# A change to a kernel

A Trainium2 kernel in raw Bass. Each change is traced through the code before it is run; then its result is given, and at the end why.

## The inputs

The reference program's inputs, by name, type and shape:

~~~text
x: float32 [1024, 512]
src: int32 [16384]
dst: int32 [16384]
L0_gnn_Wq: float32 [512, 512]
L0_gnn_bq: float32 [512]
L0_gnn_Wk: float32 [512, 512]
L0_gnn_bk: float32 [512]
L0_gnn_Wv: float32 [512, 512]
L0_gnn_bv: float32 [512]
L0_mix_W_in: float32 [512, 512]
L0_mix_b_in: float32 [512]
L0_mix_W_q: float32 [64, 4]
L0_mix_W_k: float32 [64, 4]
L0_mix_W_v: float32 [64, 64]
L0_mix_W_out: float32 [512, 512]
L0_mix_b_out: float32 [512]
L0_ffn_weight: float32 [512, 512]
L0_ffn_bias: float32 [512]
L1_gnn_Wq: float32 [2, 512, 512]
L1_gnn_bq: float32 [2, 512]
L1_gnn_Wk: float32 [2, 512, 512]
L1_gnn_Wv: float32 [2, 512, 512]
L1_gnn_Wo: float32 [2, 512, 512]
L1_gnn_bo: float32 [2, 512]
L1_gnn_W1: float32 [2, 256, 512]
L1_gnn_b1: float32 [2, 256]
L1_gnn_W2: float32 [2, 512, 256]
L1_gnn_b2: float32 [2, 512]
L1_gnn_g1: float32 [2, 512]
L1_gnn_beta1: float32 [2, 512]
L1_gnn_g2: float32 [2, 512]
L1_gnn_beta2: float32 [2, 512]
L1_gnn_ln_g: float32 [512]
L1_gnn_ln_b: float32 [512]
L1_mix_Wqkv: float32 [512, 1536]
L1_mix_Wout: float32 [512, 512]
L1_mix_bout: float32 [512]
L1_ffn_and_w1: float32 [160, 160]
L1_ffn_and_b1: float32 [160]
L1_ffn_and_w2: float32 [160, 160]
L1_ffn_and_b2: float32 [160]
L1_ffn_or_w1: float32 [160, 160]
L1_ffn_or_b1: float32 [160]
L1_ffn_or_w2: float32 [160, 160]
L1_ffn_or_b2: float32 [160]
L1_ffn_xor_w1: float32 [160, 160]
L1_ffn_xor_b1: float32 [160]
L1_ffn_xor_w2: float32 [160, 160]
L1_ffn_xor_b2: float32 [160]
~~~

## The kernel

This version passes the check below. Parts that the changes do not touch are left out, as marked.

~~~python
import numpy as np
import concourse.bass as bass
from concourse import mybir
from contextlib import ExitStack
N = 1024
D = 512
E = 16384
P = 128
TT = N // P
FC = D // P
EC = E // P
H = 8
DH = D // H
R = 4
L = 2
# ... lines 16 to 23 left out
GC = 4
SHIFT = EC
RING = GC
UNITS = H * TT
LAG = 4
LAG0 = 2
# ... lines 30 to 56 stand in the diff
    ("b0", 0), ("kq", 0), ("q0", 0), ("qtr", 0), ("ekt", 0), ("q0", 1), ("kx", 0), ("qsT", 0)]
BETWEEN = [
    [("kxT", 0), ("v0", 0), ("xmT", 0)],
    [("kvT", 0), ("v0", 1)],
    [("mixM", 0), ("v0", 2)],
    [("v0", 3), ("mixout", 0)],
    [("mixout", 1), ("mixout", 2)],
    [("mixout", 3), ("q0", 2)],
    [("q0", 3)],
# ... lines 66 to 71 left out
def job_table():
    jobs = []
    def add(name, count, engines):
        for i in range(count):
            jobs.append(((name, i), engines[i % len(engines)]))
    A, V = "act", "dve"
    add("bounds", 1, [V])
    on_act = ("b0", "kq", "ekt", "kx", "qsT", "kxT", "kvT", "mixM")
    for job in BEFORE_COUNTS:
        jobs.append((job, A if job[0] in on_act else V))
    for t in range(TT):
        jobs.append((("counts", t), A))
        for job in BETWEEN[t]:
            jobs.append((job, A if job[0] in on_act else V))
    add("adjT", TT, [V, A])
    for n in range(TT + LAG0 + 1):
        if n == 7:
            add("wsum", 1, [V])
        if n < TT:
            jobs.append((("score0", n), V))
        if 0 <= n - LAG0 < TT:
            jobs.append((("turn0", n - LAG0), V))
        if n - LAG0 >= 1:
            jobs.append((("attn0", n - LAG0 - 1), V))
        if n == TT + LAG0 - 1:
            jobs.append((("xT1", 0), "dve_xT"))
    for job in AFTER_ATTN0:
        jobs.append((job, {"v1": A, "xT1": "dve_xT", "xT2": "dve_xT"}.get(job[0], V)))
    for job in AFTER_KEYS1:
        jobs.append((job, V))
    add("mixM1", 2, [V])
    jobs.extend([(("den", 3), V), (("gv0", 0), V)])
    add("zb", FC, [V])
    jobs.extend([(("gv0", 1), A), (("gv0", 2), V), (("gv0", 3), A)])
    add("mixout1", 4, [V])
    for l in range(L):
# ... lines 108 to 114 stand in the diff
        add(f"f{l}", FC, [V])
    add("gT", 4, [V])
    add("fT", 2, [V, A])
    add("hid", 2 * HG, [V, A])
    add("y", 2, [V, A])
    add("yT", 2, [V])
    return jobs
JOBS = job_table()
INDEX = {name: j for j, (name, _) in enumerate(JOBS)}
EVAC_COUNT = {}
_seen = {"act": 0, "dve": 0, "dve_xT": 0}
for _name, _engine in JOBS:
# ... lines 127 to 133 left out
for _l in range(L):
# ... lines 135 to 139 left out
SPLIT_WEIGHTS = ["v1", "k1", "q1", "gv0", "gq0", "gk0", "go0", "gq1", "gk1", "go1"]
# ... lines 141 to 144 left out
WEIGHTS += [("gq0", 1), ("gk0", 0), ("w120", 0), ("go0", 1), ("gq1", 1), ("gk1", 0), ("w121", 0), ("go1", 1)]
WSLOT = dict(WEIGHTS)
W_ROUND, W_BEFORE = {}, {}
for _s in range(WSLOTS):
    _names = [n for n, s in WEIGHTS if s == _s]
    for _i, _n in enumerate(_names):
        W_ROUND[_n], W_BEFORE[_n] = _i + 1, _names[_i - 1] if _i else None
def build(nc, a, out):
# ... lines 153 to 157 left out
    with ctx:
        def sb(name, shape, dt=fp32):
            return ctx.enter_context(nc.sbuf_tensor(name, shape, dt))
        def sem(name):
            return ctx.enter_context(nc.semaphore(name))
        X = sb("X", [P, TT, D])
        xn_at = nc.sbuf_base
        x_at = xn_at - 4 * TT * D
        XN = sb("XN", [P, TT, D])
        xt_at = nc.sbuf_base
        XT = sb("XT", [P, FC, N])
        qs_at = nc.sbuf_base
        QZ = sb("QZ", [P, 2, 2, N])
        QS = nc.alloc_sbuf_tensor_at("QS", [P, 2, 2, D], fp32r, offset=qs_at)
        ks_at = nc.sbuf_base
        KR = sb("KR", [P, 2, N])
        KS0 = nc.alloc_sbuf_tensor_at("KS0", [P, 2, N], fp32r, offset=ks_at)
        ag_at = nc.sbuf_base
        AG = sb("AG", [P, FC, N])
        mask_at = nc.sbuf_base
        MASK = sb("MASK", [P, TT, N])
        pt_at = nc.sbuf_base
        PT = sb("PT", [P, 12288])
        KS = [KS0, nc.alloc_sbuf_tensor_at("KS1", [P, 2, N], fp32r, offset=pt_at + 4 * 10240)]
        sm_at = nc.sbuf_base
        SM = sb("SM", [P, 2, N])
        w_at = nc.sbuf_base
        W = sb("W", [P, WSLOTS, FC * D])
        bc_at = nc.sbuf_base
        BC = sb("BC", [P, 2, D])
        ident = sb("ident", [P, P])
        ones_at = nc.sbuf_base
        ones = sb("ones", [P, P])
        QF = sb("QF", [P, D])
        cols = sb("cols", [P, NCOL])
        st = sb("st", [P, TT, 6])
        mv = sb("mv", [P, TT, 2])
        rstd = sb("rstd", [P, TT])
        nm = sb("nm", [P, 8])
        ls = sb("ls", [P, 2, 16])
# ... lines 198 to 203 stand in the diff
        ag, kr = flat(AG), flat(KR)
        iota = PT[:, 8192:8704].bitcast(fp16)
        dstrow = PT[:, 8704:8704 + RING * 64].bitcast(bf16).rearrange("p (r n) -> p r n", r=RING)
        idx_i = PT[:, 9216:9600].bitcast(i32)
        dst_f, src_f, drow_f = PT[:, 9600:9600 + EC + 3 * GC], PT[:, 9744:9744 + EC + 3 * GC], PT[:, 1024:1152]
        zeros = PT[:, 9888:10144].bitcast(bf16)
# ... lines 210 to 226 left out
        X0R, X0L = split_at("X0R", xt_at, [P, FC, N]), split_at("X0L", ag_at, [P, FC, N])
        Q0R, Q0L = split_at("Q0R", w_at + 4 * FC * D, [P, FC, N]), split_at("Q0L", qs_at, [P, FC, N])
        V0R, V0L = split_at("V0R", xn_at, [P, TT, D]), split_at("V0L", pt_at, [P, TT, D])
        P0R, P0L = ([split_at(f"P0{c}{n}", at + 4 * N * r, [P, TT, P]) for n, at in enumerate((pt_at + 4 * 10240, w_at + 4 * 2 * FC * D))]
                    for r, c in enumerate("RL"))
# ... lines 232 to 239 left out
        def split_part(name, shape):
            n = shape[1] * shape[2]
            o[0] += n
            return split_at(name, mask_at + 4 * (5 * N + o[0] - n), shape)
# ... lines 244 to 270 left out
        XTR, XTL = split_at("XTR", ag_at, [P, FC, N]), split_at("XTL", xt_at, [P, FC, N])
# ... lines 272 to 278 left out
        for l in range(L):
            ROUNDED.update({f"gq{l}": W2R, f"gk{l}": QHIGH, f"go{l}": W2R})
            REST.update({f"g{k}{l}": WL[WSLOT[f"g{k}{l}"]] for k in "qko"})
        M1R, M1L = QLOW, split_at("M1L", pt_at + 4 * 9216, [P, FC, D])
        SXR, AGR, AGL = split_at("SXR", x_at, [P, FC, N]), split_at("AGR", x_at, [P, FC, N]), split_at("AGL", ag_at, [P, FC, N])
        gv1_whole = PT[:, 0:FC * D].rearrange("p (k n) -> p k n", k=FC)
        Q1R, Q1L = split_at("Q1R", pt_at + 4 * 4096, [P, FC, N]), split_at("Q1L", pt_at, [P, FC, N])
        QT1 = PT[:, 0:4096].rearrange("p (c n) -> p c n", c=FC)
        PTr = PT[:, 0:8192].rearrange("p (b e s n) -> p b e s n", b=2, e=2, s=TT)
        SMs = [SM[:, 0, :], SM[:, 1, :], PT[:, 8192:9216], PT[:, 9216:10240]]
# ... lines 289 to 291 left out
        HT = PT[:, 0:HG * 2 * N].rearrange("p (g n) -> p g n", g=HG)
# ... lines 293 to 298 left out
        FT = nc.alloc_sbuf_tensor_at("FT", [P, 2 * N], fp32r, offset=qs_at + 4 * 2048)
# ... lines 300 to 315 left out
        psum_full, dve_evacuated, act_evacuated, xT_evacuated = (
            sem(n) for n in ("psum_full", "dve_evacuated", "act_evacuated", "xT_evacuated"))
        w_loaded = [sem(f"w_loaded{s}") for s in range(WSLOTS)]
        row_loaded = [sem(f"row_loaded{s}") for s in range(2)]
        x_loaded = [sem(f"x_loaded{j}") for j in range(4)]
        idx_loaded, cols_loaded, bd_loaded, nib_loaded, v1_loaded = (
            sem(n) for n in ("idx_loaded", "cols_loaded", "bd_loaded", "nib_loaded", "v1_loaded"))
        const_made, bd_cleared, blk_made, i16_made = (
            sem(n) for n in ("const_made", "bd_cleared", "blk_made", "i16_made"))
        pool_link, dve_link = sem("pool_link"), sem("dve_link")
        bounds_made, onehot_ready, onehot_used, mm_bounds = (
            sem(n) for n in ("bounds_made", "onehot_ready", "onehot_used", "minmax_made"))
        sums_made, bnd_made = sem("prefix_sums_made"), sem("bnd_made")
        state_moved, state_rounded, state_rest, state_whole, x_back, gv1_loaded = (
# ... lines 330 to 335 stand in the diff
        v_loaded, mixrows_loaded, ones_row_made, x_var, x_std, x_shift_made = (
            sem(n) for n in ("v_loaded", "mixrows_loaded", "ones_row_made", "x_var", "x_std", "x_shift_made"))
        wq_rounded, m_rounded, m0_split, wv_rounded, wv_split, x0_rounded, keys_normed = (
            sem(n) for n in ("wq_rounded", "m_rounded", "m0_split", "wv_rounded", "wv_split", "x0_rounded", "keys_normed"))
        counts_floored, logs_taken, mask_made = sem("counts_floored"), sem("logs_taken"), sem("mask_made")
        negm_made, masked0, probs0 = sem("negm_made"), sem("masked0"), sem("probs0")
        rows_normed, var_ready, std_ready = sem("rows_normed"), sem("var_ready"), sem("std_ready")
        keys_max_ready, keys_exp, queries_shifted, queries_exp, queries_normed = (
            sem(n) for n in ("keys_max_ready", "keys_exp", "queries_shifted", "queries_exp", "queries_normed"))
        x2_var, x2_std, x2_shift_made = (sem(n) for n in ("x2_var", "x2_std", "x2_shift_made"))
        wstat, wsign, wmean, ffn_row = sem("w_sums"), sem("w_signs"), sem("w_mean"), sem("ffn_row_used")
        kneg, kexp, x1_biased = sem("min_ready"), sem("elu_exp"), sem("x1_biased")
        probs, recips, bn_ready, state_ready, act_chunk_ready = (
            sem(n) for n in ("probs", "recips", "bn_ready", "state_ready", "act_chunk_ready"))
        q_rounded, q_split, k_rounded, sel_made = (sem(n) for n in ("q_rounded", "q_split", "k_rounded", "sel_made"))
        v0_rounded, q0_rounded, p0_rounded = (sem(n) for n in ("v0_rounded", "q0_rounded", "p0_rounded"))
        xT_rounded, w_rounded, w_split, x_spilled, ffn_made, ffn_added, z_inverted, z_spread_act, z_spread_dve = (
            sem(n) for n in ("xT_rounded", "w_rounded", "w_split", "x_spilled", "ffn_made", "ffn_added", "z_inverted", "z_spread_act", "z_spread_dve"))
        m1_rounded, q1_scaled_rounded, q1_scaled_split = (
            sem(n) for n in ("m1_rounded", "q1_scaled_rounded", "q1_scaled_split"))
        hid_ready, stored = sem("features_ready"), sem("stored")
        y_summed, mean_taken, y_squared = sem("y_summed"), sem("mean_taken"), sem("y_squared")
        shift_added, out_summed, nibbles_added, hid_cleared, w1_split, sum_ready = (
            sem(n) for n in ("shift_added", "out_summed", "nibbles_added", "hid_cleared", "w1_split", "sum_coefficients_ready"))
        slot_of = lambda name, i: psum[:, INDEX[(name, i)] % 4, :]
        def evacuated(name, i):
            engine = JOBS[INDEX[(name, i)]][1]
            return {"dve": dve_evacuated, "act": act_evacuated, "dve_xT": xT_evacuated}[engine], EVAC_COUNT[(name, i)]
        def own_p0(i):
            return 1 if i in (5, 7) else 0
        def full(eng, name, i):
            eng.wait_ge(psum_full, INDEX[(name, i)] + 1)
            return slot_of(name, i)
        def done(eng, name, i):
            eng.wait_ge(*evacuated(name, i))
# ... lines 371 to 375 left out
        def split_source(eng, name):
            if name == "v1":
                eng.wait_ge(v1_loaded, 16)
                return v1_whole
            w_ready(eng, name)
            return wtile(name)
        def w_ready(eng, name):
            eng.wait_ge(w_loaded[WSLOT[name]], 16 * W_ROUND[name])
        def row(name):
            return BC[:, ROWS.index(name) % 2, :]
# ... lines 386 to 397 stand in the diff
            "wqT": ("M", 1), "wkT": ("score0", TT - 1), "winT": ("attn0", TT - 1), "win": ("xmT", 0),
            "wout": ("mixM", 0), "ffn": ("ffn", 3), "k1": ("k1", 3), "q1": ("q1", 3),
            "wout1": ("mixout1", 3)}
        for l in range(L):
            LAST_USE.update({"gv0": ("gv0", 3), f"gq{l}": (f"q{l}g", H - 1), f"gk{l}": (f"k{l}g", H - 1),
                             f"go{l}": (f"wo{l}", 3), f"w12{l}": (f"f{l}", 3)})
        block = ctx.enter_context(nc.Block())
        @block.sync
        def _(sp):
            sp.dma_start(idx_i, a["idx"]).then_inc(idx_loaded, 16)
            def load_row(n):
                sp.dma_start(BC[:, n % 2, :], a["rows"][n:n + 1, :].broadcast_to([P, D])).then_inc(row_loaded[n % 2], 16)
            def load_weight(name):
                s = WSLOT[name]
                if W_BEFORE[name]:
                    sp.wait_ge(psum_full, INDEX[LAST_USE[W_BEFORE[name]]] + 1)
                if name.startswith("w12"):
                    l = int(name[-1])
                    sp.dma_start(W[:, s, :], a["w12"][l]).then_inc(w_loaded[s], 16)
                else:
                    sp.dma_start(wtile(name), a[name].rearrange("(k p) n -> p k n", p=P)).then_inc(w_loaded[s], 16)
            for name in ("wqT", "wkT"):
                load_weight(name)
            x_v = a["x"].rearrange("(t p) d -> p t d", p=P)
            for j in range(4):
                sp.dma_start(X[:, 2 * j:2 * j + 2, :], x_v[:, 2 * j:2 * j + 2, :]).then_inc(x_loaded[j], 16)
            load_weight("winT")
            sp.dma_start(bias_rows, a["brows"].unsqueeze(0).broadcast_to([P, 2, D])).then_inc(bias_rows_loaded, 16)
            sp.dma_start(wqn, a["wq"].rearrange("(c p) n -> p c n", p=P)).then_inc(wqn_loaded, 16)
            sp.dma_start(cols[:], a["cols"]).then_inc(cols_loaded, 16)
            sp.dma_start(wkn, a["wk"].rearrange("(c p) n -> p c n", p=P)).then_inc(wkn_loaded, 16)
            sp.dma_start(wv0, a["v0"].rearrange("(k p) n -> p k n", p=P)).then_inc(v_loaded, 16)
            sp.dma_start(QF[32:34, :], a["mixrows"]).then_inc(mixrows_loaded, 16)
            for name, _ in WEIGHTS[3:6]:
                load_weight(name)
            sp.wait_ge(psum_full, INDEX[("mixout", 3)] + 1)
            load_row(0)
            load_row(1)
            load_weight("k1")
            sp.dma_start(v1_whole, a["v1"].rearrange("(k p) n -> p k n", p=P)).then_inc(v1_loaded, 16)
            for name in ("q1", "wout1", "gv0", "gq0", "gk0"):
                load_weight(name)
            spill_v = a["spill"].rearrange("p (t d) -> p t d", t=TT)
            for j in range(4):
                done(sp, "mixout1", j)
# ... lines 443 to 454 stand in the diff
            sp.wait_ge(psum_full, INDEX[(f"wo{L - 1}", 3)] + 1)
            sp.dma_start(X[:], spill_v).then_inc(x_back, 16)
            sp.wait_ge(hid_cleared, 1)
            for at in range(0, P, 32):
                for r0, n, row0 in ((0, 2, 0), (44, 3, 2)):
                    sp.dma_start(W1s[at + row0:at + row0 + n, :].rearrange("r (k e) -> r k e", k=3),
                                 a["nw1"][:, r0:r0 + n, :].rearrange("k r e -> r k e")).then_inc(nib_loaded, 16)
                sp.dma_start(W1s[at + 5:at + 6, :], a["nb1"]).then_inc(nib_loaded, 16)
            for g in range(HG):
                for k in range(3):
                    h0, h1 = max(GU * g, GE * k), min(GU * (g + 1), GE * (k + 1))
                    if h0 < h1:
                        sp.dma_start(w2m[h0 - GU * g:h1 - GU * g, g, k:k + 1],
                                     a["nw2"][k:k + 1, h0 - GE * k:h1 - GE * k].rearrange("k e -> e k")).then_inc(nib_loaded, 16)
            sp.dma_start(b2bc, a["nb2"].broadcast_to([P, 3])).then_inc(nib_loaded, 16)
            sp.wait_ge(stored, 32)
        @block.gpsimd
        def _(pool):
# ... lines 473 to 489 left out
            nc.gpsimd.iota(iota, [[1, N]], base=0, channel_multiplier=0,
# ... lines 491 to 559 left out
            for l in range(L):
# ... lines 561 to 563 left out
                for j in range(H):
                    done(pool, f"q{l}g", j)
                    if j >= 2:
                        pool.wait_ge(psum_full, INDEX[(f"score{l}g", 8 * j - 9)] + 1)
# ... lines 568 to 570 left out
                pool.wait_ge(psum_full, INDEX[(f"q{l}g", H - 1)] + 1)
# ... lines 572 to 576 left out
                for n in range(H // 2 - 1):
                    done(pool, f"rsum_bc{l}g", n)
# ... lines 579 to 581 left out
            pool.wait_ge(psum_full, INDEX[(f"turn{L - 1}g", UNITS - 1)] + 1)
# ... lines 583 to 592 left out
            pool.wait_ge(psum_full, INDEX[(f"wo{L - 1}", 3)] + 1)
# ... lines 594 to 601 left out
        def _(act):
            def copy_out(dst, name, i, view=None):
# ... lines 604 to 609 left out
            def round_xT(n, j):
                src = full(act, f"xT{n}", j).rearrange("p (c n) -> p c n", c=FC)
                if n == 2:
                    act.wait_ge(psum_full, INDEX[("ffn", j)] + 1)
# ... lines 614 to 625 left out
            def read_bounds(t):
                act.wait_ge(bounds_made, 1)
                ranges.append((act.value_load(bnd_i[t:t + 1, 0:1], min_val=0, max_val=EC - 1),
# ... lines 629 to 649 left out
            copy_out(bcol, "b0", 0, lambda s: s[0:97, 0:1])
# ... lines 651 to 659 left out
            def round_query(i):
                src = full(act, "q0", i)
# ... lines 662 to 669 left out
            copy_out(ek, "ekt", 0, lambda s: s[:, 0:256].rearrange("p (t n) -> p t n", t=TT))
# ... lines 671 to 676 left out
            copy_out(qsT[0:32, :], "qsT", 0, lambda s: s[0:32, :])
# ... lines 678 to 681 left out
            for t in range(TT):
# ... lines 683 to 694 left out
                copy_out(MASK[:, t, :], "counts", t)
                for name, i in BETWEEN[t]:
                    if name == "kxT":
                        copy_out(kxT, "kxT", 0, four32)
                    elif name == "kvT":
                        copy_out(kvT, "kvT", 0, four32)
                    elif name == "mixM":
                        copy_out(mixM[0:32, :], "mixM", 0, lambda s: s[0:32, 0:D])
# ... lines 703 to 705 left out
                    elif name == "q0":
# ... lines 707 to 710 left out
            for n in range(TT + LAG0 + 1):
# ... lines 712 to 717 left out
                if 0 <= i < TT:
                    last_reader = {5: None, 6: 4, 7: 5}.get(i, i - 1 if i else None)
                    if last_reader is not None:
                        act.wait_ge(psum_full, INDEX[("attn0", last_reader)] + 1)
# ... lines 722 to 732 left out
            act.wait_ge(psum_full, INDEX[("score0", TT - 1)] + 1)
# ... lines 734 to 752 left out
            def copy_v1(j):
                copy_out(V1[:, 2 * j:2 * j + 2, :, 0:P], "v1", j, lambda s: s.rearrange("p (t c d) -> p t c d", t=2, c=FC))
# ... lines 755 to 765 left out
            act.wait_ge(psum_full, INDEX[("k1", 3)] + 1)
            round_weight(2)
            for j in range(4):
                if j == 3:
                    act.wait_ge(psum_full, INDEX[("q1", 3)] + 1)
# ... lines 771 to 773 left out
            act.wait_ge(psum_full, INDEX[("mixM1", 1)] + 1)
# ... lines 775 to 780 left out
            for j in range(FC):
                done(act, "zb", j)
                nc.scalar.activation(Q1R[:, j, :], QT1[:, j, :], ACT.Copy).then_inc(q1_scaled_rounded, 1)
                if j == 1:
                    copy_out(GV[:, 2:4, :], "gv0", 1, lambda s: s.rearrange("p (t d) -> p t d", t=2))
            act.wait_ge(psum_full, INDEX[("mixM1", 1)] + 1)
            round_weight(4)
            copy_out(GV[:, 6:8, :], "gv0", 3, lambda s: s.rearrange("p (t d) -> p t d", t=2))
            round_weight(5)
            for l in range(L):
# ... lines 791 to 797 left out
                for j in (1, 3) if l else ():
                    copy_out(GV[:, 2 * j:2 * j + 2, :], f"gv{l}", j, lambda s: s.rearrange("p (t d) -> p t d", t=2))
                    if j == 1:
                        round_weight(8)
                def exp_unit(n):
                    act.wait_ge(*evacuated(f"score{l}g", n))
                    pair, e, t = unit(n)
                    if n % 16 == 0 and n >= 32:
                        act.wait_ge(recips, H // 2 * l + pair - 1)
                    nc.scalar.activation(SMs[n % SMB], SMs[n % SMB], ACT.Exp, bias=nm[:, n % 8:n % 8 + 1], scale=-1.0,
                                         accum_out=ls[:, pair % 2, 2 * t + e:2 * t + e + 1]).then_inc(probs, 1)
                def exp_until(n):
# ... lines 810 to 816 stand in the diff
                        if n >= 2:
                            act.wait_ge(psum_full, INDEX[(f"score{l}g", 8 * n - 9)] + 1)
                        done(act, f"q{l}g", n)
                        nc.scalar.activation(QS[:, n % 2, 0, :], QF[:], ACT.Copy).then_inc(q_rounded, 1)
                    elif step == "k":
                        pair, hs = n // 2, slice(n % 2 * D, (n % 2 + 1) * D)
# ... lines 823 to 829 stand in the diff
                        exp_until(n - 1)
                        if n == 55:
# ... lines 832 to 838 stand in the diff
                            act.wait_ge(state_moved, 16)
                        copy_out(AG[:, n // 4, n % 4 * 256:(n % 4 + 1) * 256], f"agg{l}g", n, lambda s: s[:, 0:256])
                def bn_chunk(n, c):
                    act.wait_ge(bn_ready, 2 * n + 1)
                    nc.scalar.activation(XT[:, c, :], XT[:, c, :], ACT.Identity, bias=bns[:, 4 + c:5 + c],
                                         scale=bns[:, c:c + 1]).then_inc(act_chunk_ready, 1)
                last = H // 2 - 1
                done(act, f"rsum_bc{l}g", last)
# ... lines 847 to 854 left out
                if l < L - 1:
# ... lines 856 to 860 left out
            take_std(3 + 4 * L, 0, TT // 2)
            take_std(4 + 4 * L, TT // 2, TT)
# ... lines 863 to 868 left out
            take_std(5 + 4 * L)
# ... lines 870 to 876 left out
            copy_out(FT[:, N:2 * N], "fT", 1)
            for i in range(1, 2 * HG, 2):
                src = full(act, "hid", i)
                nc.scalar.activation(HT[0:GU, i // 2, N:2 * N], src[0:GU, :], ACT.Relu).then_inc(act_evacuated, 1)
            copy_out(YS[:, N:2 * N], "y", 1)
# ... lines 882 to 885 left out
        def _(dve):
# ... lines 887 to 920 left out
            def copy_out(dst, name, i, view=None):
# ... lines 922 to 960 left out
            def read_bounds(t):
                dve.wait_ge(bounds_made, 1)
                ranges.append((dve.value_load(bnd_i[t:t + 1, 0:1], min_val=0, max_val=EC - 1),
# ... lines 964 to 1010 left out
            def between(name, i):
# ... lines 1012 to 1016 left out
                elif name == "q0":
                    src = full(dve, "q0", i)
# ... lines 1019 to 1041 left out
            between("q0", 0)
# ... lines 1043 to 1057 left out
            between("q0", 1)
# ... lines 1059 to 1079 left out
            for n in range(TT + LAG0 + 1):
# ... lines 1081 to 1089 left out
                if n < TT:
                    src = full(dve, "score0", n)
                    if n >= 2:
                        dve.wait_ge(psum_full, INDEX[("turn0", n - 2)] + 1)
# ... lines 1094 to 1196 left out
            for name, j in AFTER_KEYS1[1:]:
# ... lines 1198 to 1201 left out
                else:
                    copy_out(kvT1, "kvT1", 0, lambda s: s[:, 0:D].rearrange("p (c n) -> p c n", c=FC))
# ... lines 1204 to 1214 left out
            copy_out(GV[:, 0:2, :], "gv0", 0, two)
# ... lines 1216 to 1221 left out
            copy_out(GV[:, 4:6, :], "gv0", 2, two)
# ... lines 1223 to 1226 left out
            for j in range(4):
                src = two(full(dve, "mixout1", j))
                nc.vector.tensor_tensor(X[:, 2 * j:2 * j + 2, :], src, X[:, 2 * j:2 * j + 2, :], ALU.add).then_inc(dve_evacuated, 1)
            def branch_and_norm(name, bias, g, be, own):
                for c in range(FC):
# ... lines 1232 to 1236 left out
                    link(nc.vector.bn_stats(st[:, 2 * c + 1, :], XT[:, c, D:N]))
                    link(nc.vector.bn_aggr(mv[:, c, :], st[:, 2 * c:2 * c + 2, :]))
                    if c == FC - 2:
                        batchnorm(g, be, 0, FC - 1, own)
                batchnorm(g, be, FC - 1, FC, own)
            def batchnorm(g, be, c0, c1, own):
# ... lines 1243 to 1249 left out
                for c in range(c0, c1):
                    if c in own:
# ... lines 1252 to 1254 left out
            for l in range(L):
                if l:
                    dve.wait_ge(state_rounded, FC)
                    for j in range(4):
                        if j % 2 == 0:
                            copy_out(GV[:, 2 * j:2 * j + 2, :], f"gv{l}", j, two)
                        js = slice(2 * j * P, 2 * (j + 1) * P)
                        dve.wait_ge(psum_full, INDEX[(f"gv{l}", j)] + 1)
                        nc.vector.tensor_tensor(XTL[:, :, js], XT[:, :, js], SXR[:, :, js].bitcast(fp32), ALU.subtract).then_inc(state_rest, 1)
                for step, n in attention_order():
                    if step == "q":
# ... lines 1266 to 1270 left out
                                                ALU.add, ALU.mult).then_inc(dve_evacuated, 1)
                    elif step == "k":
                        src = full(dve, f"k{l}g", n)
                        dve.wait_ge(k_rounded, H * l + n + 1)
                        own, hs = KS[n // 2 % 2], slice(n % 2 * D, (n % 2 + 1) * D)
                        nc.vector.tensor_tensor(own[:, 1, hs], src[:, 0:D], own[:, 0, hs].bitcast(fp32),
# ... lines 1277 to 1283 stand in the diff
                        nc.vector.tensor_tensor_reduce(out=SMs[n % SMB], in0=src, in1=MASK[:, unit(n)[2], :],
# ... lines 1285 to 1292 stand in the diff
                            before = (f"rsum_bc{l}g", n - 1) if n else ("rsum_bc0g", H // 2 - 1)
                            dve.wait_ge(psum_full, INDEX[before] + 1)
                        dve.wait_ge(sel_made, 1)
                        link(nc.vector.tensor_copy(rT[0:16, :], src[0:16, 0:P]))
                        nc.vector.tensor_tensor(rT[32:48, :], src[0:16, 0:P], rT[0:16, :].bitcast(fp32),
                                                ALU.subtract).then_inc(dve_evacuated, 1)
                    elif step == "rsum_bc":
                        done(dve, f"agg{l}g", 4 * n + 3)
                        src = full(dve, f"rsum_bc{l}g", n)
                        nc.vector.tensor_tensor(AG[:, n, :], AG[:, n, :], src, ALU.mult).then_inc(dve_evacuated, 1)
# ... lines 1303 to 1309 stand in the diff
                        own = ls[:, n // 16 % 2, :]
                        link(nc.vector.scalar_tensor_tensor(rl[:], own, 1e-16, own, ALU.add, ALU.max))
                        nc.vector.reciprocal(rl[:], rl[:]).then_inc(recips, 1)
                dve.wait_ge(state_whole, FC * (l + 1))
                branch_and_norm(f"wo{l}", f"gbo{l}", f"g1{l}", f"be1{l}", (0, 1, 3))
                dve.wait_ge(act_chunk_ready, 3 * l + 1)
                branch_and_norm(f"f{l}", f"gb2{l}", f"g2{l}", f"be2{l}", (0, 3))
            made = {}
            def step(key, ins):
# ... lines 1319 to 1321 left out
            for t in range(TT + 1):
                if t < TT:
                    src = full(dve, "gT", t // 2) if t % 2 == 0 else slot_of("gT", t // 2)
                    step(("stats", t), nc.vector.bn_stats(st[:, t, :], two(src)[:, t % 2, :]))
                if t >= 1:
                    dve.wait_ge(dve_link, made["stats", t - 1])
                    step(("moments", t - 1), nc.vector.bn_aggr(mv[:, t - 1, :], st[:, t - 1, :]))
# ... lines 1329 to 1334 left out
            for n in range(TT + 1):
                t = n
                if t < TT:
# ... lines 1338 to 1340 left out
                    ins = nc.vector.scalar_tensor_tensor(SM[:, t % 2, 0:D], src, mv[:, t, 0:1], row("L1_gnn_ln_g"),
                                                         ALU.subtract, ALU.mult)
                    if t % 2 == 0:
                        step(("scaled", t), ins)
                    else:
                        ins.then_inc(dve_evacuated, 1)
                if n == 0:
                    continue
# ... lines 1349 to 1366 left out
            step("last_moments", nc.vector.tensor_scalar(rstd[:, TT - 1:TT], mv[:, TT - 1, 1:2], EPS, None, ALU.add))
# ... lines 1368 to 1371 left out
            step("centred", nc.vector.tensor_tensor(XN[:, :, 0:4], X[:, :, 0:4],
# ... lines 1373 to 1375 left out
            step("threshold", nc.vector.scalar_tensor_tensor(half_up, rstd[:], 0.5, neg_mean, ALU.mult, ALU.subtract))
            step("inverse", nc.vector.reciprocal(inv_std, rstd[:]))
# ... lines 1378 to 1381 left out
            step("bits", last)
# ... lines 1383 to 1385 left out
            step("flag_cols", nc.vector.tensor_tensor(XN[:, :, 0:4], XN[:, :, 0:4],
# ... lines 1387 to 1407 left out
            copy_out(FT[:, 0:N], "fT", 0)
# ... lines 1409 to 1415 left out
            for i in range(0, 2 * HG, 2):
                src = full(dve, "hid", i)
                nc.vector.tensor_scalar(HT[0:GU, i // 2, 0:N], src[0:GU, :], 0.0, None, ALU.max).then_inc(dve_evacuated, 1)
            copy_out(YS[:, 0:N], "y", 0)
# ... lines 1420 to 1444 left out
        def _(pe):
            waited = {}
            def wait(s, v):
                if waited.get(id(s), 0) < v:
                    pe.wait_ge(s, v)
                    waited[id(s)] = v
            def begin(name, i):
                j = INDEX[(name, i)]
                if j >= 4:
                    wait(*evacuated(*JOBS[j - 4][0]))
                return slot_of(name, i)
            def need(name, *idx):
                for i in idx:
                    wait(*evacuated(name, i))
            def mm(o_, lhsT, rhs, start, stop):
                return nc.tensor.matmul(o_, lhsT, rhs, start=start, stop=stop)
            def end(ins):
                ins.then_inc(psum_full, 1)
# ... lines 1463 to 1492 left out
            def split_token_major(name, wr, wl, jobs=range(4)):
                xt = "xT1" if name == "ffn" else "xT2"
                for j in jobs:
                    slot = begin(name, j)
                    need(xt, j)
# ... lines 1498 to 1507 left out
            def split_weight(name):
                wait(w_split, SPLIT_WEIGHTS.index(name) + 1)
                return ROUNDED[name], REST[name]
            def turn(slot_part, src):
                rows, n = src.shape[0], src.shape[1]
                return nc.tensor.transpose(slot_part, src, ident[0:rows, 0:rows])
            def xT(n, j):
                slot = begin(f"xT{n}", j)
                pe.wait_ge(rows_normed, TT * n + 2 * j + 2)
                for c in range(FC):
                    for t in (2 * j, 2 * j + 1):
                        at = (2 * c + t % 2) * P
                        last = turn(slot[:, at:at + P], (XN1 if n == 1 else XN)[:, t, c * P:(c + 1) * P])
# ... lines 1521 to 1532 left out
            def mixer_step(name, i):
# ... lines 1534 to 1568 left out
                elif name == "kq":
                    need("wqk", 0)
                    wait(wcol_made, 2)
# ... lines 1572 to 1601 left out
                elif name == "xmT":
                    need("kxT", 0)
# ... lines 1604 to 1608 left out
                elif name == "kvT":
                    need("xmT", 0)
                    for c in range(FC):
                        last = mm(slot[:, 32 * c:32 * c + 32], bdv, xmT[:, c, :], True, True)
                elif name == "mixM":
                    need("kvT", 0)
# ... lines 1615 to 1617 left out
                elif name == "mixout":
                    need("mixM", 0)
                    need("qsT", 0)
# ... lines 1621 to 1625 left out
                elif name == "q0":
                    need("M", 0, 1)
                    need("xT0", *range(4))
# ... lines 1629 to 1660 left out
            need("counts", *range(TT))
            for i in range(TT):
                slot = begin("adjT", i)
                for s in range(TT):
                    last = turn(slot[:, s * P:(s + 1) * P], MASK[:, s, i * P:(i + 1) * P])
                end(last)
            need("q0", *range(FC))
            for n in range(TT + LAG0 + 1):
# ... lines 1669 to 1681 left out
                if 0 <= i < TT:
                    slot = begin("turn0", i)
                    pe.wait_ge(probs0, i + 1)
                    for s in range(TT):
                        last = turn(slot[:, s * P:(s + 1) * P], SM[:, i % 2, s * P:(s + 1) * P])
                    end(last)
                i = n - LAG0 - 1
                if i >= 0:
                    slot = begin("attn0", i)
                    need("v0", *range(4))
                    need("turn0", i)
# ... lines 1693 to 1695 left out
            for name, j in AFTER_ATTN0:
                if name in ("xT1", "xT2"):
                    xT(int(name[-1]), j)
                elif name == "ffn":
                    wait(wsign, 1)
# ... lines 1701 to 1704 left out
            need("k1", 3)
            need("v1", 3)
            def denominators(slot, c):
                need("kv1", 0)
                need("q1", c)
# ... lines 1710 to 1712 left out
            for name, j in AFTER_KEYS1:
# ... lines 1714 to 1718 left out
                elif name == "kvT1":
                    need("kv1", 0)
                    for c in range(FC):
                        last = turn(slot[:, c * P:(c + 1) * P], kvm[:, c, :])
# ... lines 1723 to 1732 left out
            need("kvT1", 0)
# ... lines 1734 to 1741 left out
            for c in range(FC):
                slot = begin("zb", c)
                wait((z_spread_act, z_spread_dve)[c % 2], c // 2 + 1)
                for t in range(TT):
                    last = turn(slot[:, t * P:(t + 1) * P], zx[:, c, t].rearrange("p e n -> p (e n)"))
                end(last)
            split_token_major("gv0", *split_weight("gv0"), jobs=(1, 2, 3))
            need("mixM1", 0, 1)
            wait(q1_scaled_split, 4)
            for j in range(4):
                slot = begin("mixout1", j)
# ... lines 1753 to 1757 left out
            def state(n, c):
                l, after_ffn = (n - 1) // 2, n % 2 == 0
                if after_ffn and c in (1, 2):
                    wait(act_chunk_ready, 3 * l + 1 + c)
                elif after_ffn:
                    wait(state_ready, 5 * l + (4 if c == 0 else 5))
                elif c == FC - 2:
                    wait(act_chunk_ready, 3 * l + 1)
                else:
                    wait(state_ready, 5 * l + 1 + min(c, 2))
            def aggregate(slot, l, g):
                for s in range(TT):
                    for e in range(2):
                        head = 2 * (g // 4) + e
                        last = mm(slot[e * DH:(e + 1) * DH, 0:2 * P], GV[:, s, head * DH:(head + 1) * DH],
                                  PTr[:, g % 2, e, s, :], s == 0, s == TT - 1)
                return last
            def both_heads(l, n):
                pair, _, t = unit(n)
                b = n // 8
                wait(q_rounded, H * l + b + 1)
                wait(q_split, H * l + b + 1)
                need(f"k{l}g", 2 * pair, 2 * pair + 1)
                slots = [slot_of(f"score{l}g", n + e) for e in range(2)]
                for hf in range(2):
                    hs = slice(hf * D, (hf + 1) * D)
                    for i, (qp, kp) in enumerate(((0, 0), (0, 1), (1, 0))):
                        for e in range(2):
                            own = slice(e * DH, (e + 1) * DH)
                            last = mm(slots[e][:, hs], QS[own, b % 2, qp, t % 4 * P:(t % 4 + 1) * P],
                                      KS[pair % 2][own, kp, hs], i == 0, i == 2)
                            if hf == 1 and i == 2:
                                end(last)
            def project(l, c, chunks):
                wr, wl = split_weight(f"go{l}")
                slot, cs = slot_of(f"wo{l}", c), slice(c * P, (c + 1) * P)
                for k in chunks:
                    if k < H // 2 - 1:
                        wait(agg_rest, (H // 2 - 1) * l + k + 1)
                    else:
                        wait(last_agg_rest, l + 1)
# ... lines 1799 to 1804 left out
            def from_state(slot, name, l, n, early):
# ... lines 1806 to 1808 left out
                if l:
                    wait(state_rest, 2 * (n % 2 + 1))
                elif not early:
                    wait(state_moved, 16)
                return parts(slot[:, 0:D], lambda k: (wr[:, k, cs], wl[:, k, cs]), lambda k: (xr[:, k, hs], XTL[:, k, hs]), FC)
            for l in range(L):
                if l:
# ... lines 1816 to 1821 stand in the diff
                    elif step == "k":
                        end(from_state(slot, f"gk{l}", l, n, l == 0 and n < 4))
                    elif step == "score":
                        if n % 2 == 1:
                            both_heads(l, n - 1)
                    elif step == "turn":
                        wait(probs, UNITS * l + n + 1)
                        for s in range(TT):
                            last = turn(slot[:, s * P:(s + 1) * P], SMs[n % SMB][:, s * P:(s + 1) * P])
                        end(last)
                    elif step == "rsum":
                        wait(recips, H // 2 * l + n + 1)
                        end(turn(slot[0:16, 0:P], rl[:]))
# ... lines 1835 to 1837 left out
                    elif step == "rsum_bc":
                        need(f"rsum{l}g", n)
                        wait(sel_made, 1)
                        for t in range(TT):
                            last = mm(slot[:, t * P:(t + 1) * P], sel[:, t, :], rT[:], True, True)
# ... lines 1843 to 1849 stand in the diff
                for c in range(2):
                    end(project(l, c, (3,)))
                for c in range(2, FC):
                    begin(f"wo{l}", c)
                    end(project(l, c, range(FC)))
                w_ready(pe, f"w12{l}")
                ws = W[:, WSLOT[f"w12{l}"], :]
                feature_major(f"h{l}", ws[:, 0:1024].rearrange("p (k n) -> p k n", k=FC), XT, count=2,
                              ready=lambda k: state(2 * l + 1, k))
                need(f"h{l}", 0, 1)
                feature_major(f"f{l}", ws[:, 1024:2048].rearrange("p (k n) -> p k n", k=2), KR, n_k=2)
            def turn_chunks(j, chunks):
                for c in chunks:
                    state(2 * L, c)
                    for hf in range(2):
                        t = 2 * j + hf
                        last = turn(slot_of("gT", j)[:, hf * D + c * P:hf * D + (c + 1) * P], XT[:, c, t * P:(t + 1) * P])
# ... lines 1867 to 1873 left out
            for q in range(2):
                slot = begin("fT", q)
                for n in range(TT):
                    last = turn(slot[:, n * P:(n + 1) * P], Fr[:, q * TT + n, :].bitcast(fp32))
                end(last)
            pe.wait_ge(w1_split, 1)
            for i in range(2 * HG):
                slot = begin("hid", i)
                need("fT", i % 2)
                for hf in range(2):
                    at = i % 2 * N + hf * D
                    last = mm(slot[0:GU, hf * D:(hf + 1) * D], W1r[:, i // 2 * GU:(i // 2 + 1) * GU], FT[:, at:at + D], True, True)
                end(last)
            for j in range(2):
                slot = begin("y", j)
                for g in range(HG):
                    need("hid", 2 * g + j)
                for hf in range(2):
                    at = j * N + hf * D
# ... lines 1893 to 1895 left out
            for j in range(2):
                slot = begin("yT", j)
                need("y", j)
                for n in range(TT):
                    last = turn(slot[:, n * P:(n + 1) * P], YS[:, (j * TT + n) * P:(j * TT + n + 1) * P])
                end(last)
def kernel(**inputs):
    import concourse.bacc as bacc
# ... lines 1904 to 1910 left out
    for l in range(L):
# ... lines 1912 to 1929 left out
        "nb2": np.stack([g[f"L1_ffn_{k}_b2"][64:65] for k in nets], axis=1),
    }
    for l in range(L):
        for k in "qkvo":
            arrays[f"g{k}{l}"] = g[f"L1_gnn_W{k}"][l].T
# ... lines 1935 to 1941 stand in the diff
        feed[f"in_{name}"] = v
        aps[name] = nc.dram_tensor(f"in_{name}", v.shape, mybir.dt.from_np(v.dtype), kind="ExternalInput").ap()
    aps["spill"] = nc.dram_tensor("spill", (P, TT * D), mybir.dt.float32, kind="Internal").ap()
    out = nc.dram_tensor("out_0", (N, D), mybir.dt.float32, kind="ExternalOutput").ap()
    build(nc, aps, out)
    r = run_bass_kernel_spmd(nc, [feed], core_ids=[0])
    return r.results[0]["out_0"]
~~~

## The check

Each version is built for the chip and then run in the instruction-level simulator with its race detector on. The run must end, and the outputs must be finite and agree with the reference within bounds. A version can fail by a data race, a semaphore race, a deadlock, NaN or inf, wrong values, a read of memory that it has not written, or a refusal by the build. The simulator fills memory that was never written with NaN and refuses most reads of bytes that still belong to an earlier tile.

## Change 1, to the kernel above

~~~diff
--- before.py
+++ after.py
@@ -30,27 +30,31 @@
 SMB = 4
 def unit(n):
     return n // 16, n % 2, n % 16 // 2
+FLIPS = [n for n in range(UNITS - 8) if n % 2 == 1]
+FLIPS_BEFORE = {n: i for i, n in enumerate(FLIPS)}
 def attention_order():
     order = [("q", 0), ("q", 1), ("k", 0), ("k", 1)]
     for n in range(0, UNITS + LAG + 4, 2):
         m = n - LAG
         if 0 <= m < UNITS:
-            order += [("turn", m), ("turn", m + 1)]
+            order += [("flip" if i in FLIPS_BEFORE else "turn", i) for i in (m, m + 1)]
         if n < UNITS:
             order += [("score", n), ("score", n + 1)]
-        if m >= 16 and m % 16 == 2:
+        if m >= 16 and m % 16 == 4 or m == UNITS + 2:
             order.append(("rsum_bc", m // 16 - 1))
-        if n % 8 == 2 and 8 <= n < UNITS - 8:
+        if n % 8 == 4 and 8 <= n < UNITS - 8:
             order.append(("q", n // 8 + 1))
         if n == 4:
             order.append(("k", 2))
-        if n % 16 == 6 and n < UNITS - 16:
-            order.append(("k", 2 * (n // 16) + 3))
-        if n % 16 == 14 and n < UNITS - 32:
-            order.append(("k", 2 * (n // 16) + 4))
+        if n == 8:
+            order.append(("k", 3))
+        if n % 8 == 0 and 16 <= n < UNITS - 16:
+            order.append(("k", n // 8 + 2))
         if m >= 16 and m % 16 == 0:
             order.append(("rsum", m // 16 - 1))
-        if m >= 4 and m % 4 == 0:
+        if m >= 6 and m % 4 == 2 and m < UNITS - 4:
+            order.append(("agg", m // 4 - 1))
+        if m in (UNITS - 4, UNITS):
             order.append(("agg", m // 4 - 1))
     return order
 BEFORE_COUNTS = [("before", 0), ("M", 0), ("M", 1), ("wqk", 0)] + [("xT0", j) for j in range(4)] + [
@@ -108,7 +112,9 @@
         if l:
             add(f"gv{l}", 4, [V, A])
         for step, i in attention_order():
-            engine = {"q": V, "k": V, "score": V, "turn": (V, A)[i % 2], "rsum": V, "rsum_bc": V, "agg": A}[step]
+            if step == "flip":
+                continue
+            engine = {"q": V, "k": V, "score": V, "turn": A if i < UNITS - 8 else (V, A)[i % 2], "rsum": V, "rsum_bc": V, "agg": A}[step]
             jobs.append(((f"{step}{l}g", i), engine))
         add(f"wo{l}", FC, [V])
         add(f"h{l}", 2, [A])
@@ -198,6 +204,7 @@
         rl = sb("rl", [P, 16])
         tiny = sb("tiny", [P, 4])
         bns = sb("bns", [P, 8])
+        FL = sb("FL", [P, 2, N])
         psum = ctx.enter_context(nc.psum_tensor("slots", [P, 4, N], fp32))
         flat = lambda t: t[:].rearrange("p a b -> p (a b)")
         qz = QZ[:].rearrange("p a b c -> p (a b c)")
@@ -330,6 +337,7 @@
             sem(n) for n in ("state_moved", "state_rounded", "state_rest", "state_whole", "x_back", "gv1_loaded"))
         agg_rounded, agg_rest, last_agg_rounded, last_agg_rest = (
             sem(n) for n in ("agg_rounded", "agg_rest", "last_agg_rounded", "last_agg_rest"))
+        flipped, blocks_moved = sem("flipped"), [sem(f"blocks_moved{r}") for r in range(2)]
         neg_dst_made, distances_made, dst_rows_ready = sem("neg_dst_made"), sem("distances_made"), sem("dst_rows_ready")
         wqn_loaded, wkn_loaded, bias_rows_loaded, wcol_made, ucol_made = (
             sem(n) for n in ("wqn_loaded", "wkn_loaded", "bias_rows_loaded", "wcol_made", "ucol_made"))
@@ -386,12 +394,18 @@
         def row_ready(eng, name):
             n = ROWS.index(name)
             eng.wait_ge(row_loaded[n % 2], 16 * (n // 2 + 1))
-        def turned(eng, copy_out, l, n):
+        def pt_free(eng, l, n):
             g = n // 4
             if g >= 2:
                 eng.wait_ge(psum_full, INDEX[(f"agg{l}g", g - 2)] + 1)
             else:
                 eng.wait_ge(psum_full, INDEX[("mixout1", 3) if l == 0 else ("gv1", 3)] + 1)
+        def moved(wait, l, n):
+            i = len(FLIPS) * l + FLIPS_BEFORE[n]
+            wait(blocks_moved[i % 2], 16 * 16 * (i // 2 + 1))
+        def turned(eng, copy_out, l, n):
+            g = n // 4
+            pt_free(eng, l, n)
             copy_out(PTr[:, g % 2, n % 2, :, n // 2 % 2 * P:(n // 2 % 2 + 1) * P], f"turn{l}g", n,
                      lambda s: s.rearrange("p (s n) -> p s n", s=TT))
         LAST_USE = {
@@ -443,12 +457,27 @@
                 sp.dma_start(spill_v[:, 2 * j:2 * j + 2, :], X[:, 2 * j:2 * j + 2, :]).then_inc(x_spilled, 16)
             sp.wait_ge(x_spilled, 16 * 4)
             sp.dma_start(SXR[:].bitcast(fp32), XTR[:].bitcast(fp32)).then_inc(state_moved, 16)
-            load_weight("w120")
-            load_weight("go0")
-            sp.wait_ge(psum_full, INDEX[("agg0g", UNITS // 4 - 1)] + 1)
-            sp.dma_start(gv1_whole, a["gv1"].rearrange("(k p) n -> p k n", p=P)).then_inc(gv1_loaded, 16)
-            for name in ("gq1", "gk1", "w121", "go1"):
-                load_weight(name)
+            def move_blocks(l, n):
+                i = len(FLIPS) * l + FLIPS_BEFORE[n]
+                sp.wait_ge(flipped, i + 1)
+                pt_free(sp, l, n)
+                own = FL[:, i % 2, :].rearrange("p (s j q) -> p s j q", s=TT, j=4)
+                q0 = n // 2 % 2 * P
+                for b in range(4):
+                    for j in range(4):
+                        sp.dma_start(PTr[32 * j:32 * j + 32, n // 4 % 2, n % 2, :, q0 + 32 * b:q0 + 32 * b + 32],
+                                     own[32 * b:32 * b + 32, :, j, :]).then_inc(blocks_moved[i % 2], 16)
+            for l in range(L):
+                if l:
+                    sp.wait_ge(psum_full, INDEX[("agg0g", UNITS // 4 - 1)] + 1)
+                    sp.dma_start(gv1_whole, a["gv1"].rearrange("(k p) n -> p k n", p=P)).then_inc(gv1_loaded, 16)
+                    for name in ("gq1", "gk1"):
+                        load_weight(name)
+                for n in FLIPS:
+                    move_blocks(l, n)
+                    if n == 45:
+                        load_weight(f"w12{l}")
+                load_weight(f"go{l}")
             sp.wait_ge(psum_full, INDEX[(f"rsum_bc{L - 1}g", H // 2 - 1)] + 1)
             load_row(2)
             load_row(3)
@@ -810,7 +839,7 @@
                     while taken[0] <= n:
                         exp_unit(taken[0])
                         taken[0] += 1
-                pt_free = (psum_full, INDEX[("mixout1", 3) if l == 0 else ("agg0g", UNITS // 4 - 1)] + 1)
+                second_keys_free = (psum_full, INDEX[("mixout1", 3) if l == 0 else ("agg0g", UNITS // 4 - 1)] + 1)
                 taken = [0]
                 for step, n in attention_order():
                     if step == "q":
@@ -823,7 +852,7 @@
                         if pair >= 2:
                             act.wait_ge(psum_full, INDEX[(f"score{l}g", 16 * pair - 17)] + 1)
                         elif pair == 1:
-                            act.wait_ge(*pt_free)
+                            act.wait_ge(*second_keys_free)
                         src = full(act, f"k{l}g", n)
                         nc.scalar.activation(KS[pair % 2][:, 0, hs], src[:, 0:D], ACT.Copy).then_inc(k_rounded, 1)
                     elif step == "score" and n >= 1:
@@ -832,7 +861,7 @@
                             round_weight(6 + 3 * l)
                     elif step == "turn":
                         exp_until(n)
-                        if n % 2 == 1:
+                        if JOBS[INDEX[(f"turn{l}g", n)]][1] == "act":
                             turned(act, copy_out, l, n)
                     elif step == "agg":
                         if l == 0:
@@ -1277,7 +1306,9 @@
                                                 ALU.subtract).then_inc(dve_evacuated, 1)
                     elif step == "score":
                         src = full(dve, f"score{l}g", n)
-                        if n >= SMB:
+                        if n >= SMB and n - SMB in FLIPS_BEFORE:
+                            dve.wait_ge(flipped, len(FLIPS) * l + FLIPS_BEFORE[n - SMB] + 1)
+                        elif n >= SMB:
                             dve.wait_ge(psum_full, INDEX[(f"turn{l}g", n - SMB)] + 1)
                         elif n >= 2:
                             dve.wait_ge(psum_full, INDEX[("mixout1", 3) if l == 0 else ("turn0g", UNITS - 1)] + 1)
@@ -1285,8 +1316,14 @@
                                                        scale=-1.0, scalar=-0.1 * NO_EDGE, op0=ALU.add, op1=ALU.min,
                                                        accum_out=nm[:, n % 8:n % 8 + 1]).then_inc(dve_evacuated, 1)
                     elif step == "turn":
-                        if n % 2 == 0:
+                        if JOBS[INDEX[(f"turn{l}g", n)]][1] == "dve":
                             turned(dve, copy_out, l, n)
+                    elif step == "flip":
+                        i = len(FLIPS) * l + FLIPS_BEFORE[n]
+                        dve.wait_ge(probs, UNITS * l + n + 1)
+                        if i >= 2:
+                            dve.wait_ge(blocks_moved[i % 2], 16 * 16 * (i // 2))
+                        nc.vector.transpose(FL[:, i % 2, :], SMs[n % SMB]).then_inc(flipped, 1)
                     elif step == "rsum":
                         src = full(dve, f"rsum{l}g", n)
                         if n or l:
@@ -1303,7 +1340,7 @@
                         if n == H // 2 - 1:
                             dve.wait_ge(last_agg_rounded, l + 1)
                             nc.vector.tensor_tensor(AGL[:, n, :], AG[:, n, :], AGR[:, n, :].bitcast(fp32), ALU.subtract).then_inc(last_agg_rest, 1)
-                    if step == "turn" and n % 16 == 15:
+                    if step in ("turn", "flip") and n % 16 == 15:
                         dve.wait_ge(probs, UNITS * l + n + 1)
                         if n > 16 or l:
                             dve.wait_ge(psum_full, INDEX[(f"rsum{l}g", n // 16 - 1) if n > 16 else ("rsum0g", H // 2 - 1)] + 1)
@@ -1816,6 +1853,8 @@
                     pe.wait_ge(gv1_loaded, 16)
                     token_major(f"gv{l}", gv1_whole, XT, ready=lambda k: state(2 * l, k))
                 for step, n in attention_order():
+                    if step == "flip":
+                        continue
                     slot = begin(f"{step}{l}g", n)
                     if step == "q":
                         end(from_state(slot, f"gq{l}", l, n, l == 0 and n < 2))
@@ -1843,7 +1882,11 @@
                         end(last)
                     elif step == "agg":
                         need(f"gv{l}", 2, 3)
-                        need(f"turn{l}g", 4 * n + 2, 4 * n + 3)
+                        for i in range(4 * n, 4 * n + 4):
+                            if i in FLIPS_BEFORE:
+                                moved(wait, l, i)
+                            else:
+                                need(f"turn{l}g", i)
                         end(aggregate(slot, l, n))
                 begin(f"wo{l}", 1)
                 project(l, 1, (0, 1, 2))
@@ -1935,7 +1978,7 @@
     fold = lambda w: w.reshape(-1, P, w.shape[1]).transpose(1, 0, 2).reshape(P, -1)
     arrays["w12"] = np.stack([np.concatenate([fold(g["L1_gnn_W1"][l].T), fold(g["L1_gnn_W2"][l].T)], axis=1)
                               for l in range(L)])
-    nc = bacc.Bacc("TRN2", target_bir_lowering=False, num_devices=1)
+    nc = bacc.Bacc("TRN2", target_bir_lowering=False, num_devices=1, dynamic_dma_scratch_size=4096)
     feed, aps = {}, {}
     for name, v in arrays.items():
         v = np.ascontiguousarray(v)
~~~

### Trace

1. Hunks in order.
- `attention_order`: odd units 1..55 become "flip". It also moves rsum_bc, q, k and agg.
- `JOBS`: flips get no job, and turns below 56 all go to ACT.
- `FL`: new SBUF buffer, [P, 2, N].
- Semaphores: `flipped` and `blocks_moved[0..1]` are added.
- `pt_free`, `moved`, `turned`: the PT wait becomes a helper.
- SP: `move_blocks` sends 16 DMAs per flip. w12 is loaded after flip 45, and go after every flip of the layer.
- ACT: one rename, and turns are chosen by job engine.
- DVE: the score wait is on `flipped`. There is a flip step, and the recips trigger also accepts "flip".
- PE: flips are skipped, and agg waits on both kinds of producer.
- `Bacc`: DMA scratch becomes 4096.

2. Does the order still cover each index once?
- agg: m=6 gives 0, m=10 gives 1, m=58 gives 13, m=60 gives 14, m=64 gives 15.
- rsum: m=16, 32, 48, 64. rsum_bc: m=20, 36, 52, 66, each after its agg 4n+3 (agg 3 at m=18, agg 15 at m=64).
- q: n=12 gives 2, and n=52 gives 7 before score 56.
- k: n=4, 8, 16, 24, 32, 40 give 2..7. Pair 3 starts at n=48 with 6 and 7 present. k4 comes after scores 16 and 17, and ACT waits for score 15.
All sixteen aggs and eight q and k jobs are there.

3. Does the block transpose give the right layout? The Trainium skill's VectorE page says the DVE transposes each 32x32 block independently. So FL[32b+c, s, j, r] = SM[32b+r, s*128+32j+c]. The target is PT row 32j+c, column q0+32b+r. The DMA writes `PTr[32 * j:32 * j + 32, ..., q0 + 32 * b:...]` from `own[32 * b:32 * b + 32, :, j, :]`, which is that mapping. Both sides keep partitions in dim 0.

4. Can FL be overwritten while a DMA reads it? Flip i=2 waits for blocks_moved[0] >= 256, which is all sixteen DMAs of flip 0 at 16 each. The last, i=55, waits for blocks_moved[1] >= 6912, the 27 earlier flips on that semaphore. Only one flip per semaphore is in flight, so mixed partial counts cannot meet `moved`. This closes on `16 * 16 * (i // 2)`.

5. Are the SM slots held? Score 5 overwrites SMs[1] and waits for flipped >= 1. Flip 1 is issued on DVE at n=4 ahead of score 5. Score 59 waits for flip 55, and score 61 waits for turn 57. Exp writes are covered by `dve.wait_ge(probs, ...)` in each flip. For layer 1, score 0's psum_full count lies after turn0g 63.

6. Does PT reuse form a cycle? The move of flip 9 (g=2) waits for agg 0. That agg is at m=6 and needs flips 1 and 3, made at m=0 and m=2. Flip 13 at m=12 waits for flip 9's move, hence for agg 0 only. In general, flip 4g+5's move needs agg g-1 at m=4g+2. This part runs forward.

7. Space: FL adds 8192 bytes per partition. The scratch argument falls to 4096, and the skill gives the usual carveout as 16 KiB, so 12288 are returned. The growth is covered. The skill does not say whether fp32 is allowed in the DVE transpose; both operands are SBUF, start at partition 0 and have dimensions divisible by 32.

8. The moved weight loads. W_BEFORE["w120"] is gk0, whose last use is k0g 7 at n=40. SP reaches that load after moving flip 45, so the wait is met. W_BEFORE["go0"] is gq0, whose last use is q0g 7 at n=52. That PE condition alone is satisfiable, but `load_weight(f"go{l}")` now stands after the whole `for n in FLIPS` loop, so behind the move of flip 55.

9. Who needs go0, and when? ACT has, in its score step:
`exp_until(n - 1)`
`if n == 55:`
`round_weight(6 + 3 * l)`
SPLIT_WEIGHTS[6] is "go0". The index reading agrees with other calls: `round_weight(2)` follows the wait for k1 and rounds q1, and 9 is go1. The body of `round_weight` is left out. The printed `split_source` reaches `w_ready(eng, name)`, a wait on w_loaded[1] at go0's round. Rounding go0 must read those bytes, so the call has to follow the load.

10. Can the load happen before that call ends? At l=0:
- ACT at score 55 has run `exp_until(54)`, so probs = 55. The earlier steps, turn 50 and score 54, reached no further. It then enters round_weight(6).
- SP must finish `move_blocks(0, 53)` and `move_blocks(0, 55)` before go0. The latter waits for flipped >= 28.
- DVE's flip 55 waits `probs >= 55 + 1 = 56`.
- The 56th increment comes from exp_unit(55). ACT issues it at the step after score 55 that calls exp_until(55) or more, namely turn 52's successors in the order: turn 52 is n=56, and score 56 calls exp_until(55).
That is after round_weight.

11. Correction to the wording in step 10: turn 52 calls only exp_until(52), which adds nothing, so score 56 is the first step to issue exp 55. The order stands: ACT waits for go0, SP waits for flip 55, DVE waits for exp 55, and exp 55 is behind ACT's wait. The skill calls the ScalarE queue strict FIFO, and a wait blocks what follows. No other line loads go0; the old load after the spill copy, right after w120, was removed.

12. Was this a cycle before? Formerly SP loaded go0 once q0g 7 was done, at n=50, with no dependence on probabilities, so ACT at 55 went on. The cycle comes from the load's new position. Layer 1 has the same shape with go1, but is never reached.

13. Remaining places. PE agg waits cover 4n..4n+3 through `moved` or `need`. The recips step at flip 15 waits for probs 16. psum slots follow JOBS, which skip flips as PE does. Nothing in these breaks earlier.

14. Weighing: layout, FL reuse, SM reuse and PT reuse close on printed waits. The go0 cycle holds on every schedule, since each edge is a fixed wait or program order. The small residual risk is a build refusal of the fp32 transpose or a left-out detail of round_weight. The forecast is that the run stops in layer 0 around score 55, with ACT, SP and DVE waiting on one another.

Verdict before the run: it deadlocks (chance of passing: 4 in 100).

### Result

The version deadlocked.

~~~text
DeadlockException: Deadlock detected!
simulate(): machine quiescent with 22 timeline(s) still parked — deadlock:
  Core 0: ACT waits for SP, SP waits for DVE, DVE waits for ACT.
  The program has branches, so an instruction said to be still to come may never run.
  Core 0: ACT is stuck at I-2629 (Activation, kernel.py:646): w_loaded1 (Sem105) is 64 and must be >= 80. SP I-644 (DMACopy, kernel.py:432) would add 16
~~~

## Trying a fix

Steps 9 to 11 found it: ACT's stop at `w_loaded1`, 64 against 80, is go0's fifth load in slot 1; the message prints that load as SP I-644 and shows the ring ACT, SP, DVE. The load belongs before the move of flip 55, in both layers.

~~~diff
--- before.py
+++ after.py
@@ -478,5 +478,6 @@
                     if n == 45:
                         load_weight(f"w12{l}")
-                load_weight(f"go{l}")
+                    if n == 49:
+                        load_weight(f"go{l}")
             sp.wait_ge(psum_full, INDEX[(f"rsum_bc{L - 1}g", H // 2 - 1)] + 1)
             load_row(2)
~~~

After flip 49, SP waits only for q7, which PE reaches at n=52. Before it come agg 10, needing flips 41 and 43, and scores 52 and 53; none needs a move held behind this load. ACT at score 55 then gets go, and exp 55 follows. Layer 1 has the same order. The remaining risk is a fault in the tail or layer 1 that the first run never reached, or a left-out line. Chance of passing: 84 in 100.

The patched version passed the check.

The pass confirms the new load position in both layers; the patched version was not run on a chip. The patch cures the fault by removing SP's dependence on flips 51, 53 and 55 before the go load. It keeps the rest of the change. In return, the move of flip 51 and later moves now stand behind SP's wait for q7. Flip 49 is not the only place: by the printed waits, the load could also stand after the move of flip 51 or 53, since DVE makes both flips without anything that ACT issues after its `round_weight` call.

## Why change 1 failed

The rule comes from the code and the message: a queue stopped at a wait issues nothing behind it. In the kernel before the change, SP loaded go0 right after w120, with no flip before it, so the load needed nothing that ACT issues after its `round_weight` call. A chip would hang too, since the waits are real and the later loads into the same slot, gq1 and go1, stand behind the go0 load on SP.

The trace in hindsight. The forecast was right, and steps 8 to 11 reached the real cycle. Step 9 relied on the left-out body of `round_weight`; the message's ACT wait confirms that reading. Step 11 says "DVE waits for exp 55". DVE likely stops earlier, at rsum_bc 2 in the n=56 round: `done(dve, f"agg{l}g", 4 * n + 3)` needs ACT's evacuation of agg 11, which follows score 55. The flip 55 edge is real but lies behind it. Step 12 says "no dependence on probabilities", which is too strong: PE reached q0g 7 only after turns up to 47, which wait for probs up to 48. It needed none that ACT issues after its call at score 55, so the conclusion stands. The pass of the patched version settles that the build and the check take the fp32 transpose and the smaller scratch, the doubt left in steps 7 and 14, and that layer 1 and the tail hold no second fault that the check finds.

To carry over. When a weight load is moved behind a loop of waits on one queue, take every wait that now stands before the load and check that neither its producers, nor anything they wait for in turn, sit behind the consumer that waits for this load.
